# A change to a kernel

A Trainium2 kernel in raw Bass. Each change is traced through the code before it is run; then its result is given, and at the end why.

## The inputs

The reference program's inputs, by name, type and shape:

~~~text
L0_attn_x: float32 [1, 2048, 128]
L0_attn_w: float32 [128]
L0_attn_u: float32 [128]
L0_attn_rk: float32 [128]
L0_attn_rv: float32 [128]
L0_attn_rr: float32 [128]
L0_attn_crk: float32 [128]
L0_attn_crr: float32 [128]
L0_attn_Wk: float32 [128, 128]
L0_attn_Wv: float32 [128, 128]
L0_attn_Wr: float32 [128, 128]
L0_attn_Wck: float32 [512, 128]
L0_attn_Wcv: float32 [128, 512]
L0_attn_Wcr: float32 [128, 128]
L0_attn_ln1_g: float32 [128]
L0_attn_ln1_b: float32 [128]
L0_attn_ln2_g: float32 [128]
L0_attn_ln2_b: float32 [128]
L0_ffn_Wqkv: float32 [6, 128, 3072]
L0_ffn_q_scale: float32 [6, 64]
L0_ffn_k_scale: float32 [6, 64]
L0_ffn_Wo: float32 [6, 1024, 128]
L0_ffn_ln_g: float32 [6, 128]
L0_ffn_ln_b: float32 [6, 128]
L0_ffn_W1: float32 [6, 128, 682]
L0_ffn_b1: float32 [6, 682]
L0_ffn_W2: float32 [6, 341, 128]
L0_ffn_b2: float32 [6, 128]
L1_attn_Wk: float32 [32, 128]
L1_attn_Wv: float32 [32, 128]
L1_attn_Wq: float32 [32, 128]
L1_attn_Wo: float32 [128, 32]
L1_attn_ckw: float32 [32, 4]
L1_attn_ckb: float32 [32]
L1_attn_cvw: float32 [32, 4]
L1_attn_cvb: float32 [32]
L1_attn_cqw: float32 [32, 4]
L1_attn_cqb: float32 [32]
L1_attn_mW1: float32 [32, 32]
L1_attn_mW2: float32 [32, 32]
L1_attn_aW: float32 [32, 128]
L1_attn_ab: float32 [32]
L1_attn_eW: float32 [32, 128]
L1_attn_eb: float32 [32]
L1_attn_tW: float32 [32, 128]
L1_attn_tb: float32 [32]
L1_attn_norm_g: float32 [128]
L1_attn_gW: float32 [128, 128]
L1_attn_gb: float32 [128]
L1_ffn_W1: float32 [128, 512]
L1_ffn_b1: float32 [512]
L1_ffn_A1: float32 [3, 128, 8]
L1_ffn_B1: float32 [3, 8, 512]
L1_ffn_R1: float32 [128, 3]
L1_ffn_W2: float32 [512, 128]
L1_ffn_b2: float32 [128]
L1_ffn_A2: float32 [3, 512, 8]
L1_ffn_B2: float32 [3, 8, 128]
L1_ffn_R2: float32 [512, 3]
L2_attn_w_qkv: float32 [128, 3072]
L2_attn_w_out: float32 [1024, 128]
L2_attn_b_out: float32 [128]
L2_ffn_fast_b: float32 [16, 16]
L2_ffn_w_fc: float32 [512, 128]
L2_ffn_w_proj: float32 [128, 512]
L2_ffn_u: float32 [512, 16]
L2_ffn_v: float32 [16, 128]
L2_ffn_gate: float32 []
L3_attn_qkv_w: float32 [384, 128]
L3_attn_qkv_b: float32 [384]
L3_attn_out_w: float32 [128, 128]
L3_attn_out_b: float32 [128]
L3_attn_decay_alpha: float32 [16]
L3_ffn_W1: float32 [512, 128]
L3_ffn_b1: float32 [512]
L3_ffn_W2: float32 [128, 512]
L3_ffn_b2: float32 [128]
~~~

## The kernel

This version passes the check below. Parts that the changes do not touch are left out, as marked.

~~~python
from contextlib import ExitStack
import numpy as np
import concourse.bass as bass
from concourse import mybir
ALU = mybir.AluOpType
ACT = mybir.ActivationFunctionType
AX = mybir.AxisListType
F32 = mybir.dt.float32
BF16 = mybir.dt.bfloat16
P = 128
T = 2048
CH = 512
# ... lines 13 to 39 left out
def program(nc, d, out, stages=(0, 1, 2, 3), branches="af"):
    with ExitStack() as ctx:
# ... lines 42 to 46 left out
        def S(name):
            if "_in" in name and name not in whole:
                whole[name] = ctx.enter_context(nc.semaphore(name))
            if name in whole:
                return whole[name]
            mine = named.setdefault(scope["branch"], {})
            if name not in mine:
                mine[name] = SHARED[len(mine)]
            return mine[name]
        def sb(name, shape, dt=F32):
            return ctx.enter_context(nc.sbuf_tensor(name, shape, dt))
        PS = ctx.enter_context(nc.psum_tensor("banks", [P, 8, CH], F32))
# ... lines 59 to 64 left out
        arena = Arena(sb("arena", [P, ASIZE])[:, :], ASIZE)
# ... lines 66 to 81 left out
        def store_act(act):
            for c in range(NCH):
                act.wait_ge(S("y_turned"), c + 1)
                nc.scalar.activation(xtok[:, 4 * c:4 * c + 4].rearrange("p a b -> p (a b)"), PS[:, c], ACT.Copy).then_inc(S("y_ready"), 1)
# ... lines 86 to 140 left out
        arena.at = NORM_END
# ... lines 142 to 202 left out
        def lf_load_scales(sp, l):
            sp.dma_start(lf_qsk, d["lf_qsk"][l].broadcast_to([P, 4 * DH])).then_inc(S("lf_qs_in"), 16)
# ... lines 205 to 267 left out
        arena.at = LF_EARLY
# ... lines 269 to 277 left out
        arena.at = LF_LATE
# ... lines 279 to 298 left out
        def rw_pe(pe):
# ... lines 300 to 320 left out
            def key(c):
# ... lines 322 to 384 left out
            key(0)
            value(0)
            receptance(0)
            key(1)
            receptance(1)
            key(2)
# ... lines 391 to 394 left out
            key(3)
# ... lines 396 to 440 left out
        def rw_act(act):
            def tables(name):
                nc.scalar.preload_act_table_set(name)
            def load(c):
                act.wait_ge(S("x_turned"), c + 1)
                nc.scalar.activation(ck(xT, c), PS[:, c], ACT.Copy).then_inc(S("xT_ready"), 1)
# ... lines 447 to 595 left out
        def rw_dve(dve):
# ... lines 597 to 614 left out
            def top(c):
                dve.wait_ge(S("rw_k"), c + 1)
                st(nc.vector.tensor_tensor_scan(sh(rw_M, c), PS[:, BK], v("w").broadcast_to([P, CH]), rw_M[:, c * CH:c * CH + 1], ALU.max, ALU.add))
# ... lines 618 to 962 left out
        def lf_act(act):
            def block_in(n, l):
# ... lines 965 to 969 left out
                nc.scalar.activation(lf_xb[0:DH, n % 4], lf_y[0:DH, 1 + t * P:1 + (t + 1) * P], ACT.Copy).then_inc(S("lf_xb"), 1)
                nc.scalar.activation(lf_xb[DH:P, n % 4], lf_y[DH:P, t * P:(t + 1) * P], ACT.Copy).then_inc(S("lf_xb"), 1)
# ... lines 972 to 986 left out
            def keep_q(n, l):
                if n >= 2:
                    act.wait_ge(S("lf_s"), l * NB + (n - 1))
                for j in range(2):
                    act.wait_ge(S("lf_tq"), l * 2 * NB + (2 * n + j + 1))
                    nc.scalar.activation(lf_qT[n % 2][:, 4 * j:4 * j + 4].rearrange("p a b -> p (a b)"), PS[:, 6 + j], ACT.Copy, scale=8.0).then_inc(S("lf_qT"), 1)
            def keep_k(n, l):
                act.wait_ge(S("lf_tk"), l * NB + (n + 1))
                k = PS[:, 4:6].rearrange("p a (b c) -> p (a b) c", c=P)
                nc.scalar.activation(lf_kT[n % 2][:, :, WIN:WIN + P], k, ACT.Copy)
                nc.scalar.activation(lf_kT[(n + 1) % 2][:, :, 0:WIN], k[:, :, P - WIN:P], ACT.Copy, scale=lf_one[:, 0:1]).then_inc(S("lf_kT"), 1)
            def keep_v(n, l):
# ... lines 999 to 1005 left out
                nc.scalar.activation(lf_V[n % 4], PS[:, 6:8].rearrange("p a b -> p (a b)"), ACT.Copy).then_inc(S("lf_v"), 1)
# ... lines 1007 to 1010 left out
            def keep_o(n, l):
# ... lines 1012 to 1014 left out
                nc.scalar.activation(lf_OT[n % 2].rearrange("p a (w q) -> p w a q", q=2 * WIN), PS[:, 0:2].rearrange("p w (a q) -> p w a q", q=2 * WIN),
                                     ACT.Copy).then_inc(S("lf_ot"), 1)
            def shifted(c, l):
# ... lines 1018 to 1021 left out
                nc.scalar.activation(lf_xc[0:DH], ck(lf_y2[:, 1:T + 1], f)[0:DH], ACT.Copy).then_inc(S("lf_xs"), 1)
                nc.scalar.activation(lf_xc[DH:P], ck(lf_y2, f)[DH:P], ACT.Copy).then_inc(S("lf_xs"), 1)
# ... lines 1024 to 1080 left out
        def lf_dve(dve):
# ... lines 1082 to 1104 left out
            def scale(n, l):
# ... lines 1106 to 1108 left out
                nc.vector.tensor_tensor(lf_qn.rearrange("p (a b) -> p a b", b=DH), PS[:, 0:4].rearrange("p a (h e) -> p (a h) e", e=DH),
                                        lf_ri.unsqueeze(2).broadcast_to([P, 2 * HEADS, DH]), ALU.mult).then_inc(S("lf_qn"), 1)
            def table(n, l):
# ... lines 1112 to 1115 left out
                for j, x in enumerate("qk"):
                    nc.vector.tensor_tensor(ck(lf_ra[:, n % 2], j, INNER).rearrange("p (h e) -> p h e", e=DH), ck(lf_qn, j, INNER).rearrange("p (h e) -> p h e", e=DH),
                                            lf_tb[:, n % 2, 2 * j * DH:(2 * j + 1) * DH].unsqueeze(1).broadcast_to([P, HEADS, DH]), ALU.mult).then_inc(S("lf_ra" + x), 1)
            def soft(n, l):
# ... lines 1120 to 1123 left out
                nc.vector.tensor_tensor(lf_E, s, lf_st[:, 0].unsqueeze(2).broadcast_to([P, HEADS, 2 * WIN]), ALU.subtract).then_inc(S("lf_sub"), 1)
# ... lines 1125 to 1129 left out
            def probs(n, l):
                dve.wait_ge(S("lf_rsum"), l * NB + (n + 1))
                nc.vector.tensor_tensor(lf_E2.rearrange("p (s h) k -> p h s k", s=2), lf_E.rearrange("p h (s k) -> p h s k", s=2),
                                        lf_st[:, 1].unsqueeze(2).unsqueeze(3).broadcast_to([P, HEADS, 2, WIN]), ALU.mult).then_inc(S("lf_prob"), 1)
# ... lines 1134 to 1196 left out
        def lf_pool(pool):
# ... lines 1198 to 1205 left out
            def rotate(n, l):
# ... lines 1207 to 1212 left out
                for j, x in enumerate("qk"):
# ... lines 1214 to 1217 left out
                    for e in range(2):
                        nc.gpsimd.tensor_tensor(r[:, :, e * H2:(e + 1) * H2], q[:, j, :, (1 - e) * H2:(2 - e) * H2],
                                                s[:, j, 1, e * H2:(e + 1) * H2].unsqueeze(1).broadcast_to([P, HEADS, H2]), ALU.mult).then_inc(S("lf_rb"), 1)
# ... lines 1221 to 1228 left out
        arena.at = 2 * NORM_END
# ... lines 1230 to 1250 left out
        def tf_early_sp(L):
            def f(sp):
# ... lines 1253 to 1255 left out
                if L == 2:
# ... lines 1257 to 1259 left out
                    sp.dma_start(tf_gate, d["tf2_gate"].broadcast_to([P, 1])).then_inc(S(n + "w_in"), 16)
# ... lines 1261 to 1307 left out
        def tf_fast_act(act):
            act.wait_ge(S("tf2_fv"), 1)
            nc.scalar.activation(tf_fv[0:16], PS[0:16, 0, 0:P], ACT.Copy).then_inc(S("tf2_fv_kept"), 1)
            act.wait_ge(S("tf2_uv"), 1)
            nc.scalar.activation(tf_uv.rearrange("p a b -> p (a b)"), PS[:, 1], ACT.Copy, scale=tf_gate).then_inc(S("tf2_uv_kept"), 1)
        def tf_turned_act(act, L):
            for j, t in enumerate((tf_inT, tf_outT)):
                act.wait_ge(S(f"tf{L}_turned"), j + 1)
                nc.scalar.activation(t.rearrange("p a b -> p (a b)"), PS[:, 2 + j], ACT.Copy).then_inc(S(f"tf{L}_wT"), 1)
# ... lines 1317 to 1331 left out
        def tf_early_dve(dve, L):
# ... lines 1333 to 1342 left out
            else:
                dve.wait_ge(S(n + "mean"), 1)
                st(nc.vector.tensor_reduce(tf_sum[:, 0:1], PS[:, 0, 0:HT], AX.X, ALU.add))
                st(nc.vector.tensor_scalar(tf_scale[:, 0:HT], tf_sum[:, 0:1].broadcast_to([P, HT]), 1 / (HT * P), 1e-8, ALU.mult, ALU.max))
# ... lines 1347 to 1583 left out
        def at_act(act):
# ... lines 1585 to 1591 left out
            def turned(l, i):
# ... lines 1593 to 1596 left out
                nc.scalar.activation(at_PT[x][:, :, 4 * b:4 * b + n, t % 2 * P + at_D:(t % 2 + 1) * P],
                                     PS[:, 5, 0:n * P].rearrange("p (h a b) -> p h a b", h=2, b=at_D), ACT.Copy).then_inc(S("at_ptB"), 1)
            def inverse(l, q):
# ... lines 1600 to 1602 left out
                nc.scalar.activation(at_R, PS[:, 7], ACT.Copy).then_inc(S("at_rk"), 1)
            def made(l, c, i):
                take(at_made(c, i), l * 24 + (12 * (c // 8 + 1) + at_made(c, i) + 1), (c // 8 + 1) % 2)
            def take(u, n, p, bank=7):
# ... lines 1607 to 1610 left out
                if j == 0:
                    nc.scalar.activation(ck(at_q[p], g), PS[:, bank], ACT.Copy, scale=at_w[:, 3 * P:3 * P + 1]).then_inc(S("at_q"), 1)
                else:
                    nc.scalar.activation(at_V[p][:, 4 * g:4 * g + 4].rearrange("p a b -> p (a b)"), PS[:, bank], ACT.Copy).then_inc(S("at_v"), 1)
# ... lines 1615 to 1716 left out
        def at_pool(pool):
            def widen(l, q):
# ... lines 1719 to 1722 left out
                nc.gpsimd.tensor_copy(at_rw.rearrange("p (a b) -> p a b", b=at_D), at_rx.rearrange("p a b -> p (a b)").unsqueeze(2).broadcast_to([P, 8, at_D])).then_inc(S("at_wide"), 1)
# ... lines 1724 to 1729 left out
        arena.at = NORM_END
        MD, MC = 32, 64
        NM = T // MC
# ... lines 1733 to 1735 left out
        tt_T = [arena.f32(4 * MD) for _ in range(2)]
        tt_woT = arena.f32(P)
        tt_gw = arena.f32(P)
        tt_L = arena.f32_3(NM, 6 * MD)
        tt_vt = arena.f32_3(NM, MD)
        tt_R = arena.f32_3(NM, MC)
        tt_RR = arena.f32_3(NM, MC)
# ... lines 1743 to 1745 left out
        tt_H = [arena.f32(MC) for _ in range(2)]
# ... lines 1747 to 1749 left out
        tt_dpf = arena.f32(MC)
        tt_n = arena.f32(4)
        tt_hq = arena.f32(MC)
        tt_m2 = arena.f32(MC)
        tt_vf = arena.f32(T)
        tt_nth = arena.f32_3(8, NCH)
        tt_ec, tt_ec2 = arena.f32_3(NM, 2), arena.f32_3(NM, 2)
        tt_k2 = arena.f32(NM)
# ... lines 1758 to 1782 left out
        row_v, lo, tok = slice(0, 32), slice(32, 64), slice(64, 128)
        key, hi, top = slice(0, 64), slice(64, 96), slice(96, 128)
        NC8 = CH // MC
        s0, rest, end = slice(0, 1), slice(1, MC), slice(MC - 1, MC)
        def part(buf, rows, c):
            return ck(buf, c)[rows].rearrange("p (n t) -> p n t", t=MC)
        def of(c):
            return slice(NC8 * c, NC8 * (c + 1))
        def one(buf, rows, n):
            return buf[rows, n * MC:(n + 1) * MC]
        def tt_sp(sp):
# ... lines 1794 to 1798 left out
            sp.dma_start(tt_T[0][key], d["tt_st"]).then_inc(S("tt_w_in"), 16)
# ... lines 1800 to 1804 left out
            for c in range(NCH):
                sp.wait_ge(S("tt_decay"), c + 1)
                for b in range(1, 3):
                    sp.dma_start(tt_L[key, of(c), 2 * MD * b:2 * MD * (b + 1)], tt_L[key, of(c), 0:2 * MD]).then_inc(S("tt_decay_in"), 16)
            at_early_sp(sp)
        def tt_rounds(eng, grad, ret):
            for n in range(NM):
                grad(n, n % 2, (lambda j: ret(n - 1, (n - 1) % 2, j)) if n else None)
        def tt_pe(pe):
# ... lines 1814 to 1822 left out
            def tokens(c, bank, first, last):
# ... lines 1824 to 1829 left out
                for i in range(first, last):
                    m = nc.tensor.matmul(PS[tok, bank, i * MC:(i + 1) * MC], part(tt_c, key, c)[:, i], ident[key, 0:64], start=True, stop=True)
                m.then_inc(S("tt_turned"), last - first)
            def rates(bank):
                pe.wait_ge(S("tt_theta"), 1)
                for i in range(NC8):
                    m = nc.tensor.matmul(PS[key, bank, NCH * i:NCH * (i + 1)], tt_th[:, i * MC:(i + 1) * MC], tt_mask[:, P:P + NCH], start=True, stop=True)
                m.then_inc(S("tt_rates"), 1)
            def key_query(c, bank, first, last):
# ... lines 1839 to 1841 left out
                for i in range(first, last):
                    m = nc.tensor.matmul(PS[tok, bank, i * MC:(i + 1) * MC], part(tt_c, lo, c)[:, i], part(tt_q0, lo, c)[:, i], start=True, stop=True)
# ... lines 1844 to 1877 left out
            projected(3)
            pe.wait_ge(S("tt_xp"), 2)
            tokens(0, 1, 0, 8)
            pe.wait_ge(S("tt_th"), 1)
            pe.wait_ge(S("mo_ar_in"), 16)
            for t in range(NB):
                m = nc.tensor.matmul(PS[:, 4, t * EZ:(t + 1) * EZ], ck(xn, t, P), mo_ar1, start=True, stop=True)
            m.then_inc(S("mo_z"), 1)
            pe.wait_ge(S("tt_th"), 2)
            mean(1, 5)
            pe.wait_ge(S("tt_th"), 3)
            key_query(0, 6, 0, 8)
            pe.wait_ge(S("tt_th"), NCH)
            mean(2, 7)
            pe.wait_ge(S("tt_xpd"), 2)
            rates(2)
            def hidden(q, m):
                u = 4 * q + m
                b = 4 + 2 * (u % 2)
                if u < 2:
                    pe.wait_ge(S("mo_zT"), NCH)
                else:
                    pe.wait_ge(S("mo_relu"), u - 1)
                    pe.wait_ge(S("mo_relud"), u - 1)
                for i in range(2):
                    nc.tensor.matmul(PS[:, b + i], mo_w1[:, m], ck(xn, 2 * q + i), start=True, stop=False, skip_group_check=True)
                for i in range(2):
                    o = 64 * i
                    nc.tensor.matmul(PS[:, b + i], mo_bm1[o:o + 32, m], mo_zT0[o:o + 32, q], start=False, stop=True, skip_group_check=True).then_inc(S("mo_hid"), 1)
            def second(c):
                pe.wait_ge(S("mo_relud" if c % 2 else "mo_relu"), 4 * (c // 2) + 4)
                if c < 2:
                    pe.wait_ge(S("tt_ogated"), NCH)
                else:
                    pe.wait_ge(S("mo_zg"), 2)
                    pe.wait_ge(S("mo_zT"), NCH + 2)
                for m in range(4):
                    nc.tensor.matmul(PS[32 * m:32 * m + 32, c % 2], mo_ar2[:, m], mo_h[c][:, m], start=True, stop=True).then_inc(S("mo_zm"), 1)
            def back(q):
                pe.wait_ge(S("mo_zp"), 2 * q + 2)
                for i in range(8):
                    t = nc.tensor.matmul(PS[:, 0, i * 32:(i + 1) * 32], mo_zp[:, i // 4, i % 4 * P:(i % 4 + 1) * P], mo_stack, start=True, stop=True)
                t.then_inc(S("mo_z"), 1)
            def turn(q):
                pe.wait_ge(S("mo_zg"), q + 2)
                for i in range(8):
                    o = 64 * (i // 4)
                    t = nc.tensor.matmul(PS[o:o + 32, 1, i % 4 * P:(i % 4 + 1) * P], mo_zg[:, i], ident, start=True, stop=True)
                    if i % 4 == 3:
                        t.then_inc(S("mo_tz"), 1)
            def base(c, bank):
                for m in range(4):
                    t = nc.tensor.matmul(PS[:, bank], mo_w2[:, m], mo_h[c][:, m], start=(m == 0), stop=False, skip_group_check=True)
            def mend(c, bank):
                o = 64 * (c % 2)
                pe.wait_ge(S("mo_zT"), NCH + c + 1)
                nc.tensor.matmul(PS[:, bank], mo_bm2[o:o + 32], mo_zT[o:o + 32], start=False, stop=True, skip_group_check=True).then_inc(S("mo_out"), 1)
            def grad(n, p, ret):
                c, s, h = n // NC8, tt_T[p], tt_H[p]
                if n:
                    pe.wait_ge(S("tt_w1"), n)
                else:
                    pe.wait_ge(S("tt_aa"), 1)
                nc.tensor.matmul(PS[lo, 0, 0:MC], s[lo, 0:32], one(tt_c, lo, n), start=True, stop=True).then_inc(S("tt_zf"), 1)
                nc.tensor.matmul(PS[tok, 0, 0:32], one(tt_c, lo, n), s[lo, 0:32], start=True, stop=True).then_inc(S("tt_zt"), 1)
                if n == 0:
                    pe.wait_ge(S("tt_kts"), 1)
                    pe.wait_ge(S("tt_vt"), 1)
                if n:
                    pe.wait_ge(S("tt_w2"), n)
# ... lines 1948 to 1965 stand in the diff
                    pe.wait_ge(S("tt_decay_in"), 32 * (c + 1))
                L = tt_L[:, n]
                pe.wait_ge(S("tt_cl"), n + 1)
                nc.tensor.matmul(PS[key, 6, 0:32], L[:, 0:64], s[:, 0:32], start=True, stop=True).then_inc(S("tt_u1"), 1)
                pe.wait_ge(S("tt_hs"), n + 1)
# ... lines 1971 to 1976 stand in the diff
                    if n % NC8 == 0:
                        pe.wait_ge(S("tt_read"), n // NC8 + 1)
                        pe.wait_ge(S("tt_wq"), n // NC8 + 1)
                    pe.wait_ge(S("tt_cl"), n + 1)
                    if n:
                        pe.wait_ge(S("tt_ret"), n)
                    nc.tensor.matmul(PS[key, 3, 0:MC], s[:, 0:64], tt_R[:, n], start=True, stop=True).then_inc(S("tt_rz"), 1)
                if j == 1:
                    pe.wait_ge(S("tt_rh"), n + 1)
                    nc.tensor.matmul(PS[tok, 3, 64:128], tt_H[p][lo], tt_hq[lo], start=True, stop=True).then_inc(S("tt_rkh"), 1)
                if j == 2:
                    pe.wait_ge(S("tt_rm"), n + 1)
                    nc.tensor.matmul(PS[lo, 3, 128:192], s[:, 64:96], tt_m2, start=True, stop=True).then_inc(S("tt_rout"), 1)
            tt_rounds(pe, grad, ret)
            ret(NM - 1, 1, 0)
            pe.wait_ge(S("mo_w_in"), 16 * 8)
            hidden(0, 0)
            ret(NM - 1, 1, 1)
            hidden(0, 1)
            ret(NM - 1, 1, 2)
            hidden(0, 2)
            pe.wait_ge(S("tt_ret"), NM)
            for c in range(NCH):
                nc.tensor.matmul(PS[:, c], tt_woT[lo], ck(tt_ret, c)[lo], start=True, stop=True).then_inc(S("tt_o"), 1)
            hidden(0, 3)
            for c in range(NCH):
                pe.wait_ge(S("tt_osq"), c + 1)
                pe.wait_ge(S("tt_okept"), c + 1)
                nc.tensor.matmul(PS[:, c], avg, ck(tt_osq, c), start=True, stop=True).then_inc(S("tt_oms"), 1)
            hidden(1, 0)
            for c in range(NCH):
                gates(c)
            hidden(1, 1)
            second(0)
            second(1)
            back(0)
            base(0, 2)
            hidden(1, 2)
            base(1, 3)
            turn(0)
            hidden(1, 3)
            mend(0, 2)
            mend(1, 3)
            second(2)
            second(3)
            base(2, 4)
            back(1)
            base(3, 5)
            turn(1)
            mend(2, 4)
            mend(3, 5)
        def tt_act(act):
            gb = tt_cw[0:96, 5:6]
            def inputs(c):
                act.wait_ge(S("tt_kvq"), c + 1)
                nc.scalar.activation(ck(tt_xp[:, 3:T + 3], c), PS[:, c], ACT.Copy).then_inc(S("tt_xp"), 1)
            def sigmoids(c):
                act.wait_ge(S("tt_gates"), c + 1)
                nc.scalar.activation(ck(tt_gate, c)[0:64], PS[0:64, 4 + c], ACT.Sigmoid, bias=gb[0:64]).then_inc(S("tt_sig"), 1)
            def thetas(c):
                nc.scalar.activation(tt_th[32 * c:32 * c + 32], PS[hi, 4 + c], ACT.Identity, bias=gb[hi]).then_inc(S("tt_th"), 1)
            def of_bank(rows, bank):
                return PS[rows, bank].rearrange("p (n t) -> p n t", t=MC)
            def keep_e(c, bank):
                act.wait_ge(S("tt_me"), c + 1)
                act.wait_ge(S("tt_delta_in"), 16)
                act.wait_ge(S("tt_set"), 5)
                nc.scalar.activation(part(tt_e, key, c)[:, :, rest], of_bank(key, bank)[:, :, rest], ACT.Identity, bias=0.05)
                nc.scalar.activation(part(tt_e, hi, c)[:, :, rest], of_bank(row_v, bank)[:, :, rest], ACT.Identity, bias=0.05)
                nc.scalar.activation(part(tt_X, hi, c)[:, :, s0], of_bank(row_v, bank)[:, :, s0], ACT.Identity, bias=0.05).then_inc(S("tt_ee"), 1)
            def keep_a(c, bank):
                nc.scalar.activation(part(tt_X, top, c)[:, :, s0], of_bank(top, bank)[:, :, s0], ACT.Identity, scale=-1.0, bias=1.0)
                nc.scalar.activation(part(tt_a, tok, c)[:, :, rest], of_bank(tok, bank)[:, :, rest], ACT.Identity, scale=-1.0, bias=1.0)
                nc.scalar.activation(part(tt_a, key, c)[:, :, rest], of_bank(tok, bank)[:, :, rest], ACT.Identity, scale=-1.0, bias=1.0).then_inc(S("tt_aa"), 1)
            def queries(c):
                act.wait_ge(S("tt_conv"), c + 1)
                nc.scalar.activation(ck(tt_q0, c)[lo], ck(tt_c, c)[hi], ACT.Copy).then_inc(S("tt_q0"), 1)
                nc.scalar.activation(ck(tt_vf, c)[lo], ck(tt_c, c)[row_v], ACT.Copy).then_inc(S("tt_vf"), 1)
            def keep_tokens(c, bank):
# ... lines 2056 to 2058 left out
                z = of_bank(tok, bank)
                nc.scalar.activation(tt_kk[tok], z[:, :, 32:64], ACT.Square).then_inc(S("tt_kk"), 1)
                nc.scalar.activation(tt_vt[tok, of(c)], z[:, :, 0:32], ACT.Copy).then_inc(S("tt_vt"), 1)
            def rows_ab(c):
                act.wait_ge(S("tt_scan"), 2 * c + 2)
                nc.scalar.activation(tt_RR[key, of(c)], part(tt_Y, tok, c), ACT.Copy).then_inc(S("tt_rows"), 1)
            def experts_turned(c):
                act.wait_ge(S("mo_tz"), 4 * c + 4)
                o = slice(64 * (c % 2), 64 * (c % 2) + 32)
                nc.scalar.activation(mo_zT0[o, c // 2], PS[32 * c:32 * c + 32, 4], ACT.Copy).then_inc(S("mo_zT"), 1)
# ... lines 2069 to 2085 left out
            act.wait_ge(S("tt_w_in"), 16 * 4)
            nc.scalar.preload_act_table_set("sigmoid_and_others")
            inputs(0)
            sigmoids(0)
            inputs(1)
            sigmoids(1)
            thetas(0)
            keep_e(0, 0)
            keep_a(0, 0)
            thetas(1)
            for c in range(2, NCH):
                sigmoids(c)
                thetas(c)
            nc.scalar.preload_act_table_set(LN_EXP_SET)
            act.wait_ge(S("tt_th"), NCH)
            nc.scalar.activation(tt_spl, tt_th, ACT.Abs).then_inc(S("tt_sp"), 1)
            act.wait_ge(S("tt_sp"), 1)
            nc.scalar.activation(tt_spl, tt_spl, ACT.Exp, scale=-1.0).then_inc(S("tt_sp"), 1)
            act.wait_ge(S("tt_sp"), 2)
            nc.scalar.activation(tt_spl, tt_spl, ACT.Ln, bias=1.0).then_inc(S("tt_sp"), 1)
            keep_tokens(0, 1)
            act.wait_ge(S("mo_sub"), 1)
            nc.scalar.activation(mo_g0, mo_g0, ACT.Exp).then_inc(S("mo_exp"), 1)
            nc.scalar.preload_act_table_set("silu_and_others")
            def relu(q, m):
                u = 4 * q + m
                act.wait_ge(S("mo_hid"), 2 * u + 1)
                nc.scalar.activation(mo_h[2 * q][:, m], PS[:, 4 + 2 * (u % 2)], ACT.Relu, bias=mo_b1[:, m:m + 1]).then_inc(S("mo_relu"), 1)
            def keep(c):
                act.wait_ge(S("mo_zm"), 4 * c + 4)
                if c >= 2:
                    act.wait_ge(S("mo_z"), 2)
                nc.scalar.activation(mo_zp[:, c % 2], PS[:, c % 2], ACT.Copy).then_inc(S("mo_zp"), 1)
            def exps(q):
                act.wait_ge(S("mo_sub"), q + 2)
                nc.scalar.activation(mo_g, mo_g, ACT.Exp).then_inc(S("mo_exp"), 1)
            def turned(c):
                o = slice(64 * (c % 2), 64 * (c % 2) + 32)
                act.wait_ge(S("mo_tz"), NB + c + 1)
                if c >= 2:
                    act.wait_ge(S("mo_out"), c - 1)
                nc.scalar.activation(mo_zT[o], PS[o, 1], ACT.Copy).then_inc(S("mo_zT"), 1)
            def outs(c):
                act.wait_ge(S("tt_o"), c + 1)
                nc.scalar.activation(ck(tt_osq, c), PS[:, c], ACT.Square).then_inc(S("tt_osq"), 1)
                nc.scalar.activation(ck(tt_o, c), PS[:, c], ACT.Copy, scale=v("norm_g")).then_inc(S("tt_okept"), 1)
            def deviation(c):
                act.wait_ge(S("tt_oms"), c + 1)
                nc.scalar.activation(ck(tt_ors, c), PS[:, c], ACT.Ln, bias=tt_eps[:, 0:1]).then_inc(S("tt_oln"), 1)
                act.wait_ge(S("tt_oln"), c + 1)
                nc.scalar.activation(ck(tt_ors, c), ck(tt_ors, c), ACT.Exp, scale=-0.5).then_inc(S("tt_ostd"), 1)
            def scaled_keys(n, at, x, name):
                nc.scalar.activation(tt_L[tok, n, at:at + 32], x, ACT.Copy, scale=tt_ec2[tok, n, 0:1])
                nc.scalar.activation(tt_L[tok, n, at + 32:at + 64], x, ACT.Copy, scale=tt_ec2[tok, n, 1:2]).then_inc(S(name), 1)
            def grad(n, p, ret):
                act.wait_ge(S("tt_zf"), n + 1)
                nc.scalar.activation(tt_H[p][lo], PS[lo, 0, 0:MC], ACT.Silu).then_inc(S("tt_hf"), 1)
                act.wait_ge(S("tt_zt"), n + 1)
                nc.scalar.activation(tt_Z[p][tok, 96:128], PS[tok, 0, 0:32], ACT.Silu).then_inc(S("tt_ht"), 1)
                nc.scalar.activation(tt_tanh[tok], PS[tok, 0, 0:32], ACT.Tanh, scale=0.5).then_inc(S("tt_tanh"), 1)
                act.wait_ge(S("tt_ht"), n + 1)
                nc.scalar.activation(tt_j[0][tok], tt_Z[p][tok, 96:128], ACT.Square, scale=2.0, accum_out=tt_n[tok, 0:1]).then_inc(S("tt_sq"), 1)
                if n % NC8 == 0:
                    act.wait_ge(S("tt_ec"), n // NC8 + 1)
                if n < NM - 1:
                    scaled_keys(n, 64, tt_Z[p][tok, 96:128], "tt_hs")
                if ret:
                    ret(0)
                if n < NM - 1:
# ... lines 2155 to 2166 stand in the diff
                    nc.scalar.activation(tt_hq[lo], PS[lo, 3, 0:MC], ACT.Silu).then_inc(S("tt_rh"), 1)
                    nc.scalar.activation(PS[key, 3, 64:128], PS[key, 3, 0:MC], ACT.Silu).then_inc(S("tt_rh2"), 1)
                else:
                    act.wait_ge(S("tt_rout"), n + 1)
                    nc.scalar.activation(one(tt_ret, lo, n), PS[lo, 3, 128:192], ACT.Copy).then_inc(S("tt_ret"), 1)
            tt_rounds(act, grad, ret)
            ret(NM - 1, 1, 0)
            relu(0, 0)
            ret(NM - 1, 1, 1)
            nc.scalar.preload_act_table_set(LN_EXP_SET)
            relu(0, 1)
            relu(0, 2)
            for c in range(NCH):
                outs(c)
            relu(0, 3)
            for c in range(NCH):
                deviation(c)
            relu(1, 0)
            keep(0)
            keep(1)
            relu(1, 1)
            exps(0)
            relu(1, 2)
            turned(0)
            turned(1)
            relu(1, 3)
            keep(2)
            keep(3)
            exps(1)
            turned(2)
            turned(3)
        def tt_dve(dve):
            st = Steps(dve, S("tt_step"))
            st(nc.vector.memset(tt_xp[:, 0:3], 0.0))
            nc.vector.memset(tt_eps, 1e-6).then_inc(S("tt_eps"), 1)
            dve.wait_ge(S("tt_w_in"), 16 * 4)
            def logits(z, g, st_, k):
                s = nc.vector.tensor_reduce(st_[:, 0], z[:, :, ER:EZ], AX.X, ALU.max)
                s.then_inc(S("mo_max"), 1)
                dve.wait_ge(S("mo_max"), k + 1)
                nc.vector.tensor_tensor(g, z[:, :, ER:EZ], st_[:, 0].unsqueeze(2).broadcast_to([P, st_.shape[2], EX]), ALU.subtract).then_inc(S("mo_sub"), 1)
            def weights(g, st_, k):
                dve.wait_ge(S("mo_exp"), k + 1)
                nc.vector.tensor_reduce(st_[:, 1], g, AX.X, ALU.add).then_inc(S("mo_sum"), 1)
                dve.wait_ge(S("mo_sum"), 2 * k + 1)
                nc.vector.reciprocal(st_[:, 1], st_[:, 1]).then_inc(S("mo_sum"), 1)
                dve.wait_ge(S("mo_sum"), 2 * k + 2)
                nc.vector.scalar_tensor_tensor(out=g, in0=g, scalar=1 / RK, in1=st_[:, 1].unsqueeze(2).broadcast_to([P, st_.shape[2], EX]), op0=ALU.mult, op1=ALU.mult).then_inc(S("mo_gate"), 1)
            def gated(z, g, zg, k):
                dve.wait_ge(S("mo_gate"), k + 1)
                dve.wait_ge(S("tt_set"), 9)
                for e in range(EX):
                    f = slice(e * RK, (e + 1) * RK)
                    t = nc.vector.tensor_tensor(zg[:, :, f], z[:, :, f], g[:, :, e:e + 1].broadcast_to([P, zg.shape[1], RK]), ALU.mult)
                t.then_inc(S("mo_zg"), 1)
            z0 = PS[:, 4, 0:NB * EZ].rearrange("p (t f) -> p t f", f=EZ)
            z1 = PS[:, 0, 0:2 * P].rearrange("p (t f) -> p t f", f=32)
            def route(q):
                dve.wait_ge(S("mo_z"), q + 2)
                logits(z1, mo_g, mo_st, q + 1)
                weights(mo_g, mo_st, q + 1)
                if q:
                    dve.wait_ge(S("mo_tz"), NB + 2)
                gated(z1, mo_g, mo_zg, q + 1)
            def added(c, bank):
                dve.wait_ge(S("mo_out"), c + 1)
                nc.vector.scalar_tensor_tensor(out=ck(xT, c), in0=PS[:, bank], scalar=v("l1b2"), in1=ck(xT, c), op0=ALU.add, op1=ALU.add).then_inc(S("x_ffn1"), 1)
            def relu(q, m):
                u = 4 * q + m
# ... lines 2236 to 2267 left out
            def decays(c):
                dve.wait_ge(S("tt_scan"), 2 * c + 2)
                dve.wait_ge(S("tt_set"), 6)
                nc.vector.tensor_tensor(tt_L[key, of(c), 32:64], mo_stack[tok].unsqueeze(1).broadcast_to([64, NC8, 32]), part(tt_Y, tok, c)[:, :, end].broadcast_to([64, NC8, 32]), ALU.mult)
                nc.vector.tensor_tensor(tt_L[row_v, of(c), 0:32], mo_stack[hi].unsqueeze(1).broadcast_to([32, NC8, 32]), part(tt_X, hi, c)[:, :, end].broadcast_to([32, NC8, 32]), ALU.mult).then_inc(S("tt_decay"), 1)
            def weighted(c):
                nc.vector.tensor_tensor(tt_R[key, of(c)], part(tt_c, tok, c), part(tt_Y, tok, c), ALU.mult).then_inc(S("tt_wq"), 1)
            def keep_rates():
                dve.wait_ge(S("tt_rates"), 1)
                nc.vector.tensor_copy(tt_nth[key], PS[key, 2, 0:NCH * NC8].rearrange("p (a b) -> p a b", b=NCH)).then_inc(S("tt_nth"), 1)
                dve.wait_ge(S("tt_nth"), 1)
            def ends(c):
                nth = tt_nth[key, :, c:c + 1]
                nc.vector.tensor_tensor(tt_ec[tok, of(c), 0:1], part(tt_X, key, c)[:, :, end], nth, ALU.mult)
                nc.vector.tensor_tensor(tt_ec[tok, of(c), 1:2], part(tt_Y, key, c)[:, :, end], nth, ALU.mult).then_inc(S("tt_ec1"), 1)
                dve.wait_ge(S("tt_ec1"), c + 1)
                nc.vector.tensor_scalar(tt_ec2[tok, of(c)], tt_ec[tok, of(c)], 2.0, None, ALU.mult).then_inc(S("tt_ec"), 1)
            def keys(c, bank):
                dve.wait_ge(S("tt_ec"), c + 1)
                dve.wait_ge(S("tt_vt"), c + 1)
                k = PS[tok, bank].rearrange("p (n f) -> p n f", f=MC)[:, :, 32:64]
                nc.vector.tensor_tensor(tt_L[tok, of(c), 0:64].rearrange("p n (b f) -> p n b f", b=2), k.unsqueeze(2).broadcast_to([64, NC8, 2, 32]),
                                        tt_ec[tok, of(c)].unsqueeze(3).broadcast_to([64, NC8, 2, 32]), ALU.mult).then_inc(S("tt_kts"), 1)
            def squares(c):
                dve.wait_ge(S("tt_kk"), c + 1)
                nc.vector.tensor_reduce(tt_k2[tok, of(c)], tt_kk[tok], AX.X, ALU.add).then_inc(S("tt_k2"), 1)
            def reads(c):
                nc.vector.scalar_tensor_tensor(out=tt_RR[tok, of(c)], in0=part(tt_Y, key, c), scalar=2.0, in1=tt_nth[key, :, c:c + 1].broadcast_to([64, NC8, MC]), op0=ALU.mult, op1=ALU.mult).then_inc(S("tt_rc"), 1)
            def mixed(c, bank):
                dve.wait_ge(S("tt_rc"), c + 1)
                dve.wait_ge(S("tt_kq"), NC8 * (c + 1))
                nc.vector.scalar_tensor_tensor(out=tt_R[tok, of(c)], in0=tt_RR[tok, of(c)], scalar=0.5, in1=PS[tok, bank].rearrange("p (n t) -> p n t", t=MC), op0=ALU.mult, op1=ALU.mult).then_inc(S("tt_read"), 1)
# ... lines 2300 to 2303 left out
                    gated(z0, mo_g0, mo_zg0, 0)
                if k == 0:
                    reads(c - 1)
                    mixed(c - 1, 6)
                if c < NCH:
                    if k == 1:
                        conv(c, 0)
                        conv(c, 1)
                    if k == 2:
                        conv(c, 2)
                        conv(c, 3)
                    if k == 3:
                        scan_x(c)
                    if k == 4:
                        scan_y(c)
                    if k == 5:
                        ends(c)
                        decays(c)
                    if k == 6:
                        keys(c, 5)
                        squares(c)
            def prepare_late(n):
                c, k = n // NC8 + 1, n % NC8
                if c < NCH and k == 5:
                    weighted(c)
            for j in range(4):
                conv(0, j)
            inputs(2)
            inputs(3)
            dve.wait_ge(S("tt_conv"), 1)
            dve.wait_ge(S("tt_aa"), 1)
            nc.vector.tensor_copy(ck(tt_q0, 0)[lo], ck(tt_c, 0)[hi]).then_inc(S("tt_q0"), 1)
            nc.vector.tensor_copy(ck(tt_vf, 0)[lo], ck(tt_c, 0)[row_v]).then_inc(S("tt_vf"), 1)
            scan_x(0)
            scan_y(0)
            decays(0)
            weighted(0)
            dve.wait_ge(S("tt_sp"), 3)
            nc.vector.scalar_tensor_tensor(out=tt_th, in0=tt_th, scalar=0.0, in1=tt_spl, op0=ALU.max, op1=ALU.add).then_inc(S("tt_theta"), 1)
            dve.wait_ge(S("mo_z"), 1)
            logits(z0, mo_g0, mo_st0, 0)
            keep_rates()
            ends(0)
            keys(0, 1)
            squares(0)
            def grad(n, p, ret):
                c, z = n // NC8, tt_Z[p]
                def twice(t):
                    return t.unsqueeze(1).broadcast_to([MC, 2, 32])
                def halves(t):
                    return t.rearrange("p (b f) -> p b f", b=2)
                prepare(n)
                dve.wait_ge(S("tt_tanh"), n + 1)
                if n:
                    dve.wait_ge(S("tt_dz"), n)
                nc.vector.scalar_tensor_tensor(out=tt_A[tok], in0=tt_tanh[tok], scalar=1.0, in1=z[tok, 96:128], op0=ALU.subtract, op1=ALU.mult).then_inc(S("tt_A"), 1)
                if n % NC8 == 0:
                    dve.wait_ge(S("tt_vf"), c + 1)
                dve.wait_ge(S("tt_pf"), n + 1)
                nc.vector.tensor_tensor(tt_dpf[lo], PS[lo, 1, 0:MC], one(tt_vf, lo, n), ALU.subtract).then_inc(S("tt_dpf"), 1)
                dve.wait_ge(S("tt_A"), n + 1)
                nc.vector.tensor_tensor(tt_B[tok], tt_tanh[tok], tt_A[tok], ALU.subtract).then_inc(S("tt_B"), 1)
                dve.wait_ge(S("tt_pt"), n + 1)
                nc.vector.tensor_tensor(z[tok, 64:96], PS[tok, 1, 0:32], tt_vt[tok, n], ALU.subtract).then_inc(S("tt_dpt"), 1)
                dve.wait_ge(S("tt_dpt"), n + 1)
                dve.wait_ge(S("tt_sq"), n + 1)
                nc.vector.tensor_tensor_reduce(tt_j[1][tok], z[tok, 64:96], z[tok, 64:96], tt_n[tok, 0:1], 1e-10, ALU.mult, ALU.add, tt_n[tok, 1:2]).then_inc(S("tt_n1"), 1)
                dve.wait_ge(S("tt_dh"), n + 1)
                dve.wait_ge(S("tt_B"), n + 1)
                nc.vector.scalar_tensor_tensor(out=halves(z[tok, 0:64]), in0=twice(tt_B[tok]), scalar=1.0, in1=twice(PS[tok, 2, 64:96]), op0=ALU.add, op1=ALU.mult).then_inc(S("tt_dz"), 1)
# ... lines 2374 to 2383 stand in the diff
                dve.wait_ge(S("tt_u1"), n + 1)
                nc.vector.tensor_copy(halves(tt_T[1 - p][key, 0:64]), twice(PS[key, 6, 0:32])).then_inc(S("tt_w1"), 1)
            def ret(n, p, j):
                if n % NC8 == 0:
                    dve.wait_ge(S("tt_rows"), n // NC8 + 1)
                dve.wait_ge(S("tt_rkh"), n + 1)
                dve.wait_ge(S("tt_rh2"), n + 1)
                nc.vector.tensor_tensor(tt_m2, tt_RR[:, n], PS[:, 3, 64:128], ALU.mult).then_inc(S("tt_rm"), 1)
            tt_rounds(dve, grad, ret)
            relu(0, 0)
            ret(NM - 1, 1, 1)
            relu(0, 1)
            relu(0, 2)
            relu(0, 3)
            relu(1, 0)
            for c in range(NCH):
                gate(c)
            for c in range(NCH):
                scaled(c)
            relu(1, 1)
            route(0)
            relu(1, 2)
            relu(1, 3)
            dve.wait_ge(S("x_attn1"), NCH)
            added(0, 2)
            added(1, 3)
            route(1)
            added(2, 4)
            added(3, 5)
        def tt_pool(pool):
            st = Steps(pool, S("tt_set"))
            st(nc.gpsimd.memset(tt_X[top], 0.0))
            pool.wait_ge(S("ln1_out"), NCH)
            for t in (tt_e, tt_a):
                for rows in (key, tok):
                    st(nc.gpsimd.memset(t[rows].rearrange("p (n t) -> p n t", t=MC)[:, :, s0], 0.0))
            st(nc.gpsimd.memset(tt_L[lo, :, 0:32], 0.0))
            st(nc.gpsimd.memset(tt_mhalf, -0.5))
            st(nc.gpsimd.memset(mo_zg0, 0.0))
            st(nc.gpsimd.memset(mo_zg, 0.0))
            def grad(n, p, ret):
                pool.wait_ge(S("tt_n2"), n + 1)
                if n:
                    pool.wait_ge(S("tt_cl"), n)
                nc.gpsimd.tensor_tensor(tt_n[tok, 3:4], tt_n[tok, 2:3], tt_mhalf[tok], ALU.pow).then_inc(S("tt_clip"), 1)
            tt_rounds(pool, grad, None)
        arena.at = NORM_END
        bi_H, bi_D, bi_G = 16, 8, NCH
        bi_R = bi_H // 2 * bi_G
        bi_QP, bi_KP = (0, 0, 0, 1, 1, 2), (0, 1, 2, 0, 1, 0)
        bi_v = [arena.f32(2 * NB * 32).rearrange("p (h t f) -> p h t f", h=2, t=NB) for _ in range(2)]
        bi_PT = [arena.f32(2 * CH) for _ in range(4)]
        bi_part = [arena.bf16(T) for _ in range(6)]
        bi_va = arena.f32(bi_H * NB * 32).rearrange("p (h t f) -> p h t f", h=bi_H, t=NB)
        bi_row = arena.f32(T)
        bi_part += [arena.bf16(T) for _ in range(3)]
        bi_alpha = arena.f32(bi_H + 1)
        bi_tmp = arena.f32(2 * (bi_H + 1)).rearrange("p (a b) -> p a b", a=2)
        bi_cut = arena.bf16(bi_H)
        bi_slope = arena.f32_3(8, 11)
        bi_a = [arena.f32(11) for _ in range(2)]
        bi_tri = arena.f32(6 * P)
        bi_trib = arena.bf16(4 * P)
        bi_aI = [arena.bf16(6 * P) for _ in range(2)]
        bi_offs = arena.f32(32)
        bi_si = [arena.f32(32).rearrange("p (a b) -> p a b", a=2) for _ in range(2)]
        bi_feat = arena.f32(3 * T)
        bi_q, bi_kl, bi_kr = ([bi_feat[:, (2 * x + p) * T // 2:(2 * x + p + 1) * T // 2].bitcast(BF16) for p in range(2)] for x in range(3))
        bi_wqk = arena.f32(2 * P)
# ... lines 2453 to 2733 left out
        def bi_early_act(act):
# ... lines 2735 to 2740 left out
            nc.scalar.activation(bi_idb, ident, ACT.Copy).then_inc(S("bi_idb"), 1)
            nc.scalar.activation(bi_trib, bi_tri[:, 0:4 * P], ACT.Copy).then_inc(S("bi_idb"), 1)
        def bi_act(act):
# ... lines 2744 to 2746 left out
            for t in range(NB):
                act.wait_ge(S("bi_vmm"), t + 1)
                nc.scalar.activation(bi_va[:, :, t], PS[:, t % 4].rearrange("p (h f) -> p h f", f=32), ACT.Copy).then_inc(S("bi_va"), 1)
# ... lines 2750 to 2752 left out
            def shift(r, j):
                p, G = bi_at(j)
                act.wait_ge(S("bi_sh"), r + 1)
                for h in range(2):
                    o = slice(64 * h + bi_own.start, 64 * h + bi_own.stop)
                    nc.scalar.activation(ck(bi_q[p], G)[o], PS[o, 2 * bi_slot("M", 13)], ACT.Copy).then_inc(S("bi_fr"), 1)
            def out_(r):
                act.wait_ge(S("bi_pv"), r * 8 + 8)
                act.wait_ge(S("bi_on"), 1 + r + 0)
                nc.scalar.activation(bi_ob, PS[:, 6], ACT.Copy).then_inc(S("bi_ok"), 1)
            def inverse(r):
                act.wait_ge(S("bi_iv"), r + 1)
                nc.scalar.activation(bi_rb, PS[:, 7], ACT.Copy).then_inc(S("bi_rk"), 1)
            def projected(r):
                act.wait_ge(S("bi_pj"), r + 1)
                act.wait_ge(S("bi_xa"), 1 + r + 0)
                nc.scalar.activation(bi_pb, PS[:, 7], ACT.Copy).then_inc(S("bi_x"), 1)
# ... lines 2770 to 2812 left out
        def bi_dve(dve):
# ... lines 2814 to 2816 left out
            def distances(n, p):
                dve.wait_ge(S("bi_sa"), n + 1)
                nc.vector.tensor_tensor(bi_si[p].rearrange("p a (s h) -> p (a s) h", h=2), bi_offs.rearrange("p (a h) -> p a h", h=2),
                                        bi_a[p][:, 6:8].unsqueeze(1).broadcast_to([P, 16, 2]), ALU.mult).then_inc(S("bi_sd"), 1)
# ... lines 2821 to 2894 left out
        def bi_pool(pool):
            def slopes(n, p):
                pool.wait_ge(S("bi_sa"), n + 1)
                for y in range(6):
                    m = nc.gpsimd.tensor_tensor(ck(bi_aI[p], y, P), ck(bi_tri, 4 + y % 2, P), bi_a[p][:, 8 + y // 2:9 + y // 2].broadcast_to([P, P]), ALU.mult)
                m.then_inc(S("bi_ai"), 1)
            def widen(r):
# ... lines 2902 to 2905 left out
                nc.gpsimd.tensor_copy(bi_sw.rearrange("p (a b) -> p a b", b=64), bi_sum.rearrange("p a b -> p (a b)").unsqueeze(2).broadcast_to([P, 8, 64])).then_inc(S("bi_wide"), 1)
# ... lines 2907 to 2915 left out
            def split(r, j):
# ... lines 2917 to 2923 left out
                zero = bi_zero.unsqueeze(1).broadcast_to([P, 2, 8])
# ... lines 2925 to 2927 left out
                nc.gpsimd.tensor_tensor(s4, bi_si[p][:, G % 2].rearrange("p (s a) -> p s a", s=2), bi_mx8.rearrange("p t h -> p (t h)").unsqueeze(1).broadcast_to([P, 2, 8]),
# ... lines 2929 to 3007 left out
def layout(**i):
# ... lines 3009 to 3090 left out
    o["at2_wo"] = np.concatenate([f["L2_attn_w_out"].reshape(8, P, P),
                                  np.broadcast_to(slope.reshape(8, 1, 2), (8, P, 2)).astype(np.float32)], 2)
# ... lines 3093 to 3103 left out
    o["at3_alpha"] = np.concatenate([np.broadcast_to(a[None], (P, 16)), np.concatenate([np.tile(a, 6), np.zeros(32, np.float32)])[:, None]], 1)
# ... lines 3105 to 3115 left out
    o["at3_off"] = np.broadcast_to(off, (P, 2, 2, 4, 2)).reshape(P, 32).astype(np.float32)
# ... lines 3117 to 3129 left out
~~~

## The check

Each version is built for the chip and then run in the instruction-level simulator with its race detector on. The run must end, and the outputs must be finite and agree with the reference within bounds. A version can fail by a data race, a semaphore race, a deadlock, NaN or inf, wrong values, a read of memory that it has not written, or a refusal by the build. The simulator fills memory that was never written with NaN and refuses most reads of bytes that still belong to an earlier tile. The race detector takes semaphore waits and drains, with what follows from them, as order. Queue order serves between TensorE's matmuls and transposes, except in the row-tile case below; on another engine it does not order a compute instruction's write after an earlier compute instruction's read, whatever the distance. It also counts as data races, when nothing orders them, two engines on one PSUM bank and 32-partition quadrant, reads included; two matmuls from different row tiles of one tiling mode into one bank and quadrant; and two Pool instructions in which different Q7 cores both read or both write the same 16 partitions, the cores being counted from each operand's start partition. A wait on an engine's compute instruction covers its earlier compute instructions. Most reads of SBUF or PSUM bytes last written under another tensor's name are refused, padding included.

## Change 1, to the kernel above

~~~diff
--- before.py
+++ after.py
@@ -1948,18 +1948,17 @@
                 pe.wait_ge(S("tt_hf"), n + 1)
                 nc.tensor.matmul(PS[lo, 1, 0:MC], s[lo, 64:96], h[lo], start=True, stop=True).then_inc(S("tt_pf"), 1)
                 nc.tensor.matmul(PS[tok, 1, 0:32], h[lo], s[lo, 64:96], start=True, stop=True).then_inc(S("tt_pt"), 1)
-                if ret:
-                    ret(0)
                 if n == 0:
                     pe.wait_ge(S("tt_nth"), 1)
                 pe.wait_ge(S("tt_dpf"), n + 1)
                 nc.tensor.matmul(PS[tok, 2, 64:96], tt_dpf[lo], s[lo, 96:128], start=True, stop=True).then_inc(S("tt_dh"), 1)
                 if ret:
-                    ret(1)
+                    ret(0)
                 prepare(n)
                 if ret:
+                    ret(1)
+                if n == NM - 1:
                     ret(2)
-                if n == NM - 1:
                     return
                 if n % NC8 == 0:
                     pe.wait_ge(S("tt_kts"), c + 1)
@@ -1971,6 +1970,8 @@
                 nc.tensor.matmul(PS[key, 2, 0:32], L[:, 64:128], s[:, 64:96], start=True, stop=True)
                 pe.wait_ge(S("tt_dps"), n + 1)
                 nc.tensor.matmul(PS[key, 2, 32:64], L[:, 128:192], s[:, 96:128], start=True, stop=True).then_inc(S("tt_u2"), 1)
+                if ret:
+                    ret(2)
             def ret(n, p, j):
                 s = tt_T[p]
                 if j == 0:
@@ -2155,12 +2156,13 @@
                     act.wait_ge(S("tt_dpt"), n + 1)
                     scaled_keys(n, 128, tt_Z[p][tok, 64:96], "tt_dps")
                 prepare(n)
+                if n < NM - 1:
+                    act.wait_ge(S("tt_u2"), n + 1)
+                    if ret:
+                        act.wait_ge(S("tt_rout"), n)
+                    nc.scalar.activation(tt_T[1 - p][key, 64:128], PS[key, 2, 0:64], ACT.Copy).then_inc(S("tt_w2"), 1)
                 if ret:
                     ret(1)
-                if n == NM - 1:
-                    return
-                act.wait_ge(S("tt_u2"), n + 1)
-                nc.scalar.activation(tt_T[1 - p][key, 64:128], PS[key, 2, 0:64], ACT.Copy).then_inc(S("tt_w2"), 1)
             def ret(n, p, j):
                 if j == 0:
                     act.wait_ge(S("tt_rz"), n + 1)
@@ -2374,10 +2376,10 @@
                 dve.wait_ge(S("tt_dz"), n + 1)
                 dve.wait_ge(S("tt_n1"), n + 1)
                 nc.vector.tensor_tensor_reduce(tt_j[2][tok], z[tok, 0:32], z[tok, 0:32], tt_k2[tok, n:n + 1], tt_n[tok, 1:2], ALU.mult, ALU.add, tt_n[tok, 2:3]).then_inc(S("tt_n2"), 1)
+                dve.wait_ge(S("tt_clip"), n + 1)
+                nc.vector.scalar_tensor_tensor(out=tt_T[p][tok], in0=tt_n[tok, 3:4].broadcast_to([MC, 128]), scalar=0.1, in1=z[tok], op0=ALU.min, op1=ALU.mult).then_inc(S("tt_cl"), 1)
                 if ret:
                     ret(1)
-                dve.wait_ge(S("tt_clip"), n + 1)
-                nc.vector.scalar_tensor_tensor(out=tt_T[p][tok], in0=tt_n[tok, 3:4].broadcast_to([MC, 128]), scalar=0.1, in1=z[tok], op0=ALU.min, op1=ALU.mult).then_inc(S("tt_cl"), 1)
                 if n == NM - 1:
                     return
                 prepare_late(n)
~~~

### Trace

1. The diff's hunks, in order.
- PE `grad`: `ret(0)` moves after `tt_dh`, and `ret(1)` moves after `prepare(n)`. `ret(2)` stays there only for n = NM-1 = 31 (bank 3, `tt_m2`, `tt_T`).
- PE: for other trips `ret(2)` follows `tt_u2`.
- ACT `grad`: the `tt_w2` copy (PS[key,2,0:64] to `tt_T[1-p][key,64:128]`) moves before `ret(1)` and gains `wait_ge(S("tt_rout"), n)`.
- DVE `grad`: the `tt_cl` instruction, writing `tt_T[p][tok]`, moves before `ret(1)`, which writes `tt_m2`.

2. First trips. At n=0 `ret` is None, so `if ret` skips both the new PE call and the new ACT wait. At n=1, p=1, ret works on round 0 with `tt_T[0]`. PE `ret(0)` needs tt_cl>=1, which round 0 gave, and skips its `tt_ret` wait because its own n is 0. It yields tt_rz=1.

3. Is there a cycle at n=1? PE reaches tt_rz only after `tt_dh`, which needs tt_dpf>=2. DVE gives that from tanh and pf, neither behind ACT `ret(0)`. ACT issues tt_ht, tt_tanh, tt_sq and tt_hs before `ret(0)`, then receives rz and gives rh=1 and rh2=1. PE runs `prepare`, then rkh=1. DVE goes through n2, Pool clip, cl=2, then rm=1. PE u1 takes cl=2, u2 takes `tt_dps` from ACT, and `ret(2)` takes rm=1 and gives rout=1. ACT meets u2>=2 and rout>=1, then issues w2. No edge points back.

4. Could the unseen `prepare` bodies close a cycle? The PE body is omitted. It still follows `ret(0)` and dh, and still precedes u1. It now precedes rkh; the DVE work waiting on rkh is `ret(1)`, then `prepare_late`. The printed `prepare_late` gives only `tt_wq` at k=5, whose printed PE consumer is `ret(0)` at the next chunk's first round. ACT `prepare` keeps its place after `ret(0)` and before w2. Printed lines show no return edge.

5. Does w2 overwrite `tt_T` while `ret(2)` still reads it? At n=9, p=1, `ret(2)` for round 8 reads `tt_T[0][:,64:96]`, and w2(9) writes `tt_T[0][key,64:128]`. PE issues `ret(2)` after u2, so the u2 wait alone would not cover it. The added wait is rout>=9, and round 8's `ret(2)` makes it exactly 9. That closes this read.

6. The other half is w1(9), into `tt_T[0][key,0:64]`. Its late reader is rz for round 8, which PE issues before u1(9). DVE waits u1>=10, and a wait covers PE's earlier matmuls. `ret(2)` does not read columns 0:64.

7. cl(9) now precedes DVE `ret(1)` and writes `tt_T[1][tok]`. The previous reader is `ret(2)` for round 7, at the end of PE trip 8. DVE has waited pf>=10 and dh>=10, both later on PE, so that read is finished. Round 8's ret uses `tt_T[0]`, the other slot.

8. Scratch buffers. `tt_m2` for round 8 is written after DVE's pf>=10 wait, past round 7's reading matmul. `tt_hq` is rewritten after rz=9, and the old rkh matmul is earlier on PE. `tt_H[0]` is rewritten by ACT in trip 10 after zf>=11, past rkh(8). `tt_Z` and `tt_n` keep their waits through cl, clip and u1.

9. Bank 3: rz writes quadrants 0-1. ACT then reads and writes them, while rkh writes only quadrants 2-3. DVE reads all four after rkh and rh2. rout writes quadrant 1 after rm, and ACT reads it after rout. The next rz has `wait_ge(S("tt_ret"), n)`, which keeps it behind that read. DVE's cl wait no longer stands for rm, but `ret(2)` still waits for rm itself.

10. Bank 2: dh writes tok and u2 writes key, different quadrants. PE waits w2 before its next pf, so u2(n+1) cannot meet ACT's copy. The moved matmuls share no new bank and quadrant across row tiles: rz and rout contract all 128 rows, while rkh is alone in bank 3's tok quadrants.

11. Last trip, n=31: PE issues `ret(0)`, `prepare`, `ret(1)`, `ret(2)`, then returns; rout=31. ACT skips w2 and runs `ret(1)`. DVE gives cl=32, then rm=31, then returns. The trailing `ret(31,1,0)` finds cl=32 and tt_ret=31, so no call is missing or doubled.

12. Arithmetic is unchanged, since each ret still reads the state before the overwrites. The new `tt_rout` wait has one incrementing engine, PE. The riskiest access is w2 against the late `ret(2)` read, closed by `act.wait_ge(S("tt_rout"), n)`. The forecast is a pass; the remaining doubt is the unseen `prepare` lines.

Verdict before the run: it passes the check (chance of passing: 88 in 100).

### Result

The version passed the check. It also gave the right result on a Trainium2 chip.

## Why change 1 passed

A near version failed with a data race:

~~~text
RaceCondition: Single-core race (core 0)
WRITE(arena) without proper synchronization with prior op READ(arena) which is PE instruction #16362, but this WRITE is only synchronized with PE instructions through #16361.
Prior Instruction I-7518 :  PE Matmult wait:S[shared42]>=1 out=[dt.float32@banks_set+132736:[[4096, 32], [1, 64]]] in=[dt.float32@arena_set+25134:[[46400, 128], [1, 64]], dt.float32@arena_set+6570:[[46400, 128], [1, 32]]] start_tensor_calc=True stop_tensor_calc=True tile_size=(128, 32) tile_position=(0, 32)  update:S[shared43]++1
[cut]
~~~

From that version to this one:

~~~diff
--- before.py
+++ after.py
@@ -2159,4 +2159,6 @@
                 if n < NM - 1:
                     act.wait_ge(S("tt_u2"), n + 1)
+                    if ret:
+                        act.wait_ge(S("tt_rout"), n)
                     nc.scalar.activation(tt_T[1 - p][key, 64:128], PS[key, 2, 0:64], ACT.Copy).then_inc(S("tt_w2"), 1)
                 if ret:
~~~

The place most easily broken is the reuse of `tt_T`. In PE trip n, `ret(2)` for round n-1 now follows the `tt_u2` matmul and reads `s[:, 64:96]` of `tt_T[1 - p]`. In the same trip ACT writes `tt_T[1 - p][key, 64:128]`, which overlaps that read on rows 0 to 63. `act.wait_ge(S("tt_u2"), n + 1)` covers PE only up to the matmul before `ret(2)`. `act.wait_ge(S("tt_rout"), n)` covers the reader itself, because round n-1 raises `tt_rout` to n.

The near version lacked only that guarded wait. Its message names a PE matmul with a 32-partition, 64-column output, tile position (0, 32), and arena operands 64 and 32 columns wide. This fits `PS[lo, 3, 128:192]`, `tt_m2` and `s[:, 64:96]`. The write was synchronized through #16361, one short of reader #16362, and `tt_u2` stands directly before `ret(2)`. The `wait:S[shared42]>=1` fits `tt_rm` for round 0, so trip 1. The writer is cut from the message; it is likely the `tt_w2` copy. The rule that an increment covers only its own and earlier PE instructions comes from the check and the message.

No cycle arises: `tt_rout` needs `tt_rm`, which needs `tt_rh2` and `tt_rkh`, and none of these needs `tt_w2` of the same trip.

The trace in hindsight. The forecast was right. Step 5 decided it: `ret(2)` of round 8 falls after the `tt_u2` wait's reach, and rout>=9 closes it. The near run confirms that this read was the exposed one. 

Step 4 rested on left-out lines, the `prepare` bodies of PE and ACT. It also did not name `tt_rows`, which DVE awaits before `tt_rm` at a chunk's first round and which `rows_ab` raises from a call that is not printed. The pass settles the doubt about deadlock there for this program in the simulator. The separate correct chip run shows that the program finished there as well.

To carry over. When a matmul that reads a double-buffered state is moved behind the matmul whose semaphore releases that buffer's overwriter, check that waits or drains, with what follows from them, also order the overwriter behind the moved reader, for example a wait on the reader's own semaphore or on that of a later matmul, and that this order closes no cycle.
